# A change to a kernel

A Trainium2 kernel in raw Bass. Each change is traced through the code before it is run; then its result is given, and at the end why.

## The inputs

From the reference program:

~~~python
kernel_name = 'mk_gnn_resnorm_d2_gnn_r8_2a0757'
~~~

The reference program's inputs, by name, type and shape:

~~~text
x: float32 [12500, 128]
src: int32 [200000]
dst: int32 [200000]
edge_attr_128: float32 [200000, 128]
L0_gnn_W_l: float32 [128, 128]
L0_gnn_W_r: float32 [128, 128]
L0_gnn_att: float32 [4, 32]
L0_gnn_bias: float32 [128]
L0_gnn_ln_gamma: float32 [128]
L0_gnn_ln_beta: float32 [128]
L1_gnn_W1: float32 [128, 128]
L1_gnn_b1: float32 [128]
L1_gnn_W2: float32 [128, 128]
L1_gnn_b2: float32 [128]
~~~

## The kernel

This version passes the check below. Parts that the changes do not touch are left out, as marked.

~~~python
from contextlib import ExitStack
import concourse.bass as bass
from concourse import mybir
F32 = mybir.dt.float32
I32 = mybir.dt.int32
ALU = mybir.AluOpType
ACT = mybir.ActivationFunctionType
AX = mybir.AxisListType
P = 128
D = 128
H = 4
C = D // H
T = 8
G = P * T
U = 4
UP = 10
R = 5
HC = C + 1
WC = H * HC + H
NA = 48
# ... lines 21 to 25 left out
EXTRA = 0
LAST = 2
REAL = 12500
SPAN = 2 * P
# ... lines 30 to 32 left out
class Group:
# ... lines 34 to 37 left out
    def times(self, a, b=0):
        return a * self.c + b if self.j is None else self.j * (self.u * a) + (a * self.c + b)
# ... lines 40 to 42 left out
    def at_least(self, n):
        return self.j is not None or self.c >= n
# ... lines 45 to 54 left out
def sweep(eng, groups, step, ends=None, layer=0, back=1):
# ... lines 56 to 67 left out
def walk(eng, tag, groups, step, back, extra=0, wants=()):
# ... lines 69 to 95 left out
def wait_alone(eng, waits, sem, value):
    eng.wait_ge(sem, value)
    eng.sem_inc(waits, 1)
class Chain:
    def __init__(self, eng, sem):
        self.eng, self.sem, self.base, self.n = eng, sem, 0, 0
    def at(self, base, n=0):
        self.base, self.n = base, n
    def mark(self, ins):
        self.n += 1
        ins.then_inc(self.sem, 1)
    def link(self, ins):
        self.mark(ins)
        self.eng.wait_ge(self.sem, self.base + self.n)
def build(nc, a, out, edges, groups, blocks):
    nodes, real = blocks * P, REAL
# ... lines 112 to 116 left out
    with ctx:
# ... lines 118 to 123 left out
        sums_table = nc.dram_tensor("sums_table", (nodes + P, WC), F32, kind="Internal").ap()
# ... lines 125 to 128 left out
        iota_i = sb("iota_i", [P, P], I32)
        node_row = sb("node_row", [P, P])
        ids_i = sb("ids_i", [P, blocks], I32)
        node_id = sb("node_id", [P, blocks])
# ... lines 133 to 135 left out
        att_col = sb("att_col", [P, 1])
        att_heads = sb("att_heads", [P, NA])
        first_row = sb("first_row", [1, P])
# ... lines 139 to 144 left out
        ends_i = sb("ends_i", [1, 2 * groups], I32)
        firsts = sb("firsts", [P, groups])
        first_f = sb("first_f", [1, groups])
        ones = sb("ones", [1, P])
        spans = sb("spans", [1, 2 * groups], I32)
        starts = sb("starts", [1, groups + EXTRA + 2], I32)
        spots = groups // U + LAST
        homes = sb("homes", [1, spots + 2], I32)
# ... lines 153 to 156 left out
        dst_near = [sb(f"dst_near{s}", [P, T + 2], I32) for s in range(U)]
        dst_row = [sb(f"dst_row{s}", [P, G + T], I32) for s in range(U)]
# ... lines 159 to 163 left out
        prod = sb("prod", [P, T, D])
        wmsg = [sb(f"wmsg{s}", [P, T, WC]) for s in range(2)]
        win = sb("win", [P, WC])
        dst_big, dst_rel = [sb(f"dst_big{s}", [P, T + 2]) for s in range(2)], sb("dst_rel", [P, T])
# ... lines 168 to 174 left out
        r_exp, first_node = sb("r_exp", [P, H]), sb("first_node", [P, U])
# ... lines 176 to 193 left out
        firsts_bank = pA[0][:, 0:groups]
# ... lines 195 to 197 left out
        def S(name):
            if name not in sems:
                sems[name] = nc.alloc_semaphore(name)
            return sems[name]
# ... lines 202 to 233 left out
        with nc.Block() as block:
            @block.sync
            def _(sp):
                for t, n in ((w_lr[:, 0:D], "W_l"), (w_lr[:, DW:DW + D], "W_r")):
                    sp.dma_start(t, a[n]).then_inc(S("products_in"), 16)
                def load(q):
                    if q.at_least(2 * R):
                        sp.wait_ge(S("x_taken"), q.times(1, 1 - 2 * R))
                    s = q.c % (2 * R)
                    sp.dma_start(ring_x[s], x_pair[q.times(1)]).then_inc(S(f"x_in{s}"), 16)
                def store(q):
# ... lines 245 to 247 left out
                    if s == R - 1:
                        sp.wait_ge(S("xr_ready"), q.times(1, 1))
                        sp.dma_start(xr_rows[:, bass.ds(q.times(1, 1 - R), R), :], xr_of[:, bass.ds(q.times(1, 1 - R), R), :])\
                          .then_inc(S("xr_out"), 16)
                for g in range(AHEAD):
                    sp.dma_start(src_idx[g][:, :], bass.AP(a["src"].tensor, g * G, [[T, P], [1, T]]))\
                      .then_inc(S(f"src_in0{g}"), 16)
                node_loop(sp, pairs, [(load, 0), (store, 7)])
            @block.gpsimd
            def _(pool):
# ... lines 258 to 261 left out
                pool.iota(iota_i[:, :], pattern=[[1, P]], base=0, channel_multiplier=0).then_inc(S("iota_ready"), 1)
                pool.iota(ids_i[:, :], pattern=[[P, blocks]], base=0, channel_multiplier=1)\
                    .then_inc(S("iota_ready"), 1)
                def add_linear(q):
                    pool.wait_ge(S("self_summed"), q.times(1, 1))
                    e_of = e_self_pair[:, q.times(1)]
                    pool.tensor_tensor(e_of, e_of, ring_w[q.c % R][:, :, D:DW], ALU.add).then_inc(S("e_made"), 1)
                node_loop(pool, pairs, [(add_linear, 0)])
            @block.tensor
            def _(pe):
                pe.wait_ge(S("ident_ready"), 1)
                def across(q):
                    pe.wait_ge(S(f"x_in{q.c % (2 * R)}"), q.use(16, 16, 2 * R))
                    if q.at_least(2):
# ... lines 276 to 280 left out
                def product(q):
                    pe.wait_ge(S("xT_ready"), q.times(1, 1))
                    if not q.at_least(1):
                        pe.wait_ge(S("products_in"), 32)
                        pe.wait_ge(S("linear_ready"), 1)
                    if q.at_least(2):
                        pe.wait_ge(S("xr_ready"), q.times(1, -1))
                        pe.wait_ge(S("self_added"), q.times(1, -1))
                    for b in range(2):
# ... lines 290 to 298 stand in the diff
                act.dma_start(att_col[:, :], a["att"].rearrange("(p o) -> p o", o=1)).then_inc(S("att_in"), 16)
                act.preload_act_table_set("natural_log_exp_and_others")
                act.wait_ge(S("eps_made"), 1)
                act.activation(warm[:, :], eps[:, :], ACT.Copy).then_inc(S("act_ready"), 1)
                ends = a["dst"][1:1 + groups * G].rearrange("(o g e) -> o g e", o=1, e=G)
                end_of = ends_i[:, :].rearrange("o (g k) -> o g k", k=2)
# ... lines 305 to 312 stand in the diff
                    n = min(P, nodes - first)
                    act.dma_start(x1_table[first:first + n, :], win[0:n, 0:D]).then_inc(S("pad_out"), 16)
                def copy_xT(q):
# ... lines 316 to 319 left out
                def copy_out(q):
                    s = q.c % R
                    act.wait_ge(S("lr_ready"), q.times(1, 1))
                    if q.at_least(R):
# ... lines 324 to 330 left out
                act.wait_ge(S("pad_out"), 16 + 16 * -(-(nodes - real) // P))
            @block.vector
            def _(v):
                done = 0
                def link(ins):
                    nonlocal done
                    done += 1
                    ins.then_inc(S("node_chain"), 1)
                    v.wait_ge(S("node_chain"), done)
                v.memset(eps[:, :], EPS).then_inc(S("eps_made"), 1)
                v.memset(win[:, :], 0.0).then_inc(S("zeros_ready"), 1)
# ... lines 342 to 344 left out
                link(v.tensor_tensor(att_part, w_lr[:, 0:D], att[:, :], ALU.mult))
                link(v.tensor_reduce(w_lr[:, D:DW], att_part.rearrange("p (h c) -> p h c", h=H), AX.X, ALU.add))
                link(v.tensor_scalar(w_lr[:, D:DW], w_lr[:, D:DW], GAT_SLOPE, None, ALU.mult))
                v.sem_inc(S("linear_ready"), 1)
                link(v.tensor_scalar(att[:, :], att[:, :], 1.0 - GAT_SLOPE, None, ALU.mult))
                v.memset(one[:, :], 1.0)
                v.memset(zero[:, :], 0.0)
                v.memset(step_pen[:, :], -BIG)
# ... lines 353 to 401 stand in the diff
                    v.wait_ge(S("xr_ready"), n)
                    r = lr_bank[q.c % 2][:, :, DW:DW + D]
                    v.tensor_tensor(h_self, ring_w[q.c % R][:, :, 0:D], r, ALU.add).then_inc(S("self_added"), 1)
                    v.wait_ge(S("self_added"), n)
                    v.scalar_tensor_tensor(h_self, h_self, 0.0, two(att), ALU.max, ALU.mult).then_inc(S("self_weighed"), 1)
                def sum_self(q):
# ... lines 408 to 427 stand in the diff
            if "xl" in tables:
                for s in range(R):
                    eng.wait_ge(S(f"xl_out{s}"), 16 * (pairs // R))
# ... lines 431 to 439 left out
        def sums_of(k0, k1):
            return msets[:, k0:k1, at_sums:at_sums + 2 * WC].rearrange("p f (b k) -> p f b k", b=2)
# ... lines 442 to 446 left out
        def at_rows(table, eng, start, width):
            at = eng.snap(start, min_val=0, max_val=nodes - SPAN)
            return bass.AP(table.tensor, at * width, [[2 * width, P], [1, 2 * width]])
# ... lines 450 to 454 left out
        def merge_phase(g):
            return 0 if not g.at_least(1) else (g.c - 1) % U + 1
# ... lines 457 to 460 left out
        clear = -(-((blocks + 1) * P) // (groups // U))
        def left_over(eng, tag, body, left, size, span=None):
            n, n16 = eng.alloc_register(f"{tag}_n"), eng.alloc_register(f"{tag}_n16")
            if span is None:
                span = [eng.alloc_register(f"{tag}_start"), eng.alloc_register(f"{tag}_count")]
                eng.load(span, left)
# ... lines 467 to 481 left out
        def load_sums(act, start, k, landed):
            act.dma_start(piece(k, at_sums, 2 * WC), at_rows(sums_table, act, start, WC)).then_inc(S(landed), 16)
# ... lines 484 to 530 left out
        def variances(v, k0, k1, tag, n):
# ... lines 532 to 539 left out
            v.tensor_scalar(st[:, :, :, 8], st[:, :, :, 7], EPS, None, ALU.add).then_inc(S(f"{tag}_var_eps"), 1)
# ... lines 541 to 543 left out
        def refine(v, k0, k1, tag, n):
# ... lines 545 to 547 left out
            v.tensor_tensor(square, guess, guess, ALU.mult).then_inc(S(f"{tag}_square"), 1)
            v.wait_ge(S(f"{tag}_square"), n)
            v.scalar_tensor_tensor(square, square, -0.5, st[:, :, :, 8], ALU.mult, ALU.mult).then_inc(S(f"{tag}_error"), 1)
            v.wait_ge(S(f"{tag}_error"), n)
            v.scalar_tensor_tensor(guess, square, 1.5, guess, ALU.add, ALU.mult).then_inc(S(f"{tag}_root"), 1)
            v.wait_ge(S(f"{tag}_root"), n)
            return v.scalar_tensor_tensor(st[:, :, :, 10], st[:, :, :, 6], -1.0, guess, ALU.mult, ALU.mult)
        def by_gamma(v, k):
            return v.tensor_tensor(in_two(piece(k, at_norm)), in_two(sum_bank[k]), two(gamma), ALU.mult)
        def load_group(sp, g):
            s = g.c % U
            sp.wait_ge(S("dst_taken0"), g.times(1, 1))
            sp.dma_start(dst_near[s][:, :], bass.AP(a["dst"].tensor, g.times(G), [[T, P], [1, T + 2]]))\
              .then_inc(S(f"near_in0{s}"), 16)
            sp.dma_start(dst_row[s][:, 0:G + 2], bass.AP(a["dst"].tensor, g.times(G), [[0, P], [1, G + 2]]))\
              .then_inc(S(f"row_in0{s}"), 16)
        def load_sources(sp, g):
            s = g.c % U
            sp.wait_ge(S("src_taken0"), g.times(1, 2))
            sp.dma_start(src_idx[s][:, :], bass.AP(a["src"].tensor, g.times(G), [[T, P], [1, T]]))\
              .then_inc(S(f"src_in0{s}"), 16)
        with nc.Block() as block:
            @block.sync
            def _(sp):
                base, n, n_more, home = (sp.alloc_register(r) for r in ("sp_base", "sp_n", "sp_n_more", "sp_home"))
                sp.reg_mov(n_more, 0)
                def window(first):
                    rows_at = sp.snap(first, min_val=0, max_val=nodes - 1)
                    return bass.AP(xr_table.tensor, rows_at * D, [[D, P], [1, D]])
                def step(g, near):
                    if g.j is None and g.c >= groups:
                        return
                    if merge_phase(g) == 3:
                        m = merge_of(g)
                        sp.load([home], homes[0:1, bass.ds(m.times(1), 1)])
                        wait_alone(sp, sp_waits, S("e_out"), 16)
                        wait_alone(sp, sp_waits, S("m_residual"), m.times(1, 1))
                        load_rows(sp, home, 0, "m_rows_in")
# ... lines 586 to 588 left out
                    if not g.at_least(1):
# ... lines 590 to 594 left out
                        sp.reg_add(n_more, n_more, 1)
                        wait_alone(sp, sp_waits, S("xr_more_used"), sp.snap(n_more, min_val=1, max_val=1 << 20))
                        sp.dma_start(xr_more[:, :], window(base)).then_inc(S("xr_more_in"), 16)
# ... lines 598 to 603 stand in the diff
                for k in range(LAST):
                    load_rows(sp, last_homes[k], 1 + k, "last_rows_in")
                for s in range(BACK):
                    sp.wait_ge(S(f"rows_free0{s}"), groups // U + 1)
                    sp.dma_start(src_idx[s][:, :], bass.AP(a["src"].tensor, s * G, [[T, P], [1, T]]))\
                      .then_inc(S(f"src_in1{s}"), 16)
            @block.gpsimd
            def _(pool):
                tables_stored(pool, ("xl",))
                with pool.Fori(0, groups // U) as j:
                    for s in range(U):
                        wait_alone(pool, pool_waits, S(f"src_in0{s}"), j * 16 + 16)
                        wait_alone(pool, pool_waits, S(f"rows_free0{s}"), j + 1)
                        for t in range(T):
                            pool.indirect_dma_start(rows[s][:, t, 0:DW], None, xl_table[:, :],
                                                    bass.IndirectOffsetOnAxis(ap=src_idx[s][:, t:t + 1], axis=0))\
                                .then_inc(S(f"gathered0{s}"), 16)
            @block.tensor
            def _(pe):
# ... lines 623 to 627 left out
                pe.sem_inc(S("xr_more_used"), 1)
                pe.sem_inc(S("node_more_used"), 1)
                pe.sem_inc(S("edge_more_used"), 1)
                pe.sem_inc(S("m_residual"), 1)
                def sources(g):
                    s, h = g.c % U, ph[0]
                    wait_alone(pe, pe_waits, S(f"gathered0{s}"), g.use(16 * T, 16 * T))
                    if g.at_least(1):
# ... lines 636 to 639 left out
                def targets(g, span):
# ... lines 641 to 645 left out
                    def further():
# ... lines 647 to 652 left out
                        pe.sem_inc(S("node_more_used"), 1)
# ... lines 654 to 667 left out
                def turn_pens(g):
                    pe.wait_ge(S("pens_made"), g.times(1, 1))
                    pe.transpose(pens_across[:, 0:P], pen_first[g.c % 2][:, T - 1:T].to_broadcast([P, H]), ident[:, :])
                    return pe.transpose(pens_across[:, P:2 * P], pen_last[g.c % 2][:, 0:1].to_broadcast([P, H]), ident[:, :])
                def sum_up(g, span):
                    w = wmsg[g.c % 2]
                    def visit(k):
                        pe.reg_add(n_win, n_win, 1)
                        for t in range(T):
                            ins = pe.matmul(pA[k][:, 0:WC], edge_of[k][:, t, :], w[:, t, :],
                                            start=(t == 0), stop=(t == T - 1))
                        return ins
                    def further():
# ... lines 681 to 684 left out
                        pe.sem_inc(S("summed"), 1)
# ... lines 686 to 689 left out
                    if not (g.j is None and g.c + 2 >= groups):
                        ins = turn_pens(g + 2)
                    ins.then_inc(S("summed"), 1)
                def pick_last(g):
                    wait_alone(pe, pe_waits, S("win_ready"), count(n_win))
                    pe.matmul(pick, last_node[:, g.c % U:g.c % U + 1], win[:, :], start=True, stop=True)\
# ... lines 696 to 706 left out
                def step(g, near):
                    more = not (g.j is None and g.c >= groups)
                    beyond = not (g.j is None and g.c + 1 >= groups)
                    if not g.at_least(1):
# ... lines 711 to 716 stand in the diff
                    if more:
                        pe.wait_ge(S("run_ready"), g.times(1, 1))
                        run_h = by_head(run)
# ... lines 720 to 730 left out
                    if g.at_least(1):
# ... lines 732 to 734 left out
                    if not g.at_least(1):
                        turn_pens(g + 1).then_inc(S("first_turned"), 1)
                    if g.at_least(1):
# ... lines 738 to 740 left out
                sweep(pe, groups, step, spans)
            @block.scalar
            def _(act):
                n, n_win, n_out, node = (act.alloc_register(r) for r in ("act_n", "act_n_win", "act_n_out", "act_node"))
                act.reg_mov(n_win, 0)
                act.reg_mov(n_out, 0)
# ... lines 747 to 753 stand in the diff
                    act.dma_start(t[:, :], a[of]).then_inc(S("late_in"), 16)
                act.dma_start(b1[:, :], a["b1"].rearrange("(p o) -> p o", o=1)).then_inc(S("late_in"), 16)
                act.dma_start(e_table.rearrange("(q p b) h -> p q (b h)", p=P, b=2),
                              e_self[:, :, :].rearrange("p (q b) h -> p q (b h)", b=2)).then_inc(S("e_out"), 16)
                def merge_load(m):
                    wait_alone(act, act_waits, S("win_out"), count(n_out) + 16)
                    load_sums(act, home, 0, "m_sums_in")
                def next_home(m):
                    act.load([home], homes[0:1, bass.ds(m.times(1, 1), 1)])
# ... lines 763 to 768 left out
                def merge_out(m, k, start):
                    act.wait_ge(S("m_b_offset"), m.times(1, 1))
                    act.wait_ge(S("x1_out"), m.times(16, 16))
# ... lines 772 to 780 stand in the diff
                        act.wait_ge(S("h_ready"), g.times(2, half + 1))
                        act.activation(relu_h[0][:, k:k + 4, :], h, ACT.Relu, scale=1.0 - GAT_SLOPE)\
                           .then_inc(S("relu_ready"), 1)
# ... lines 784 to 786 left out
                def keep(g, span, between):
                    def visit(k):
# ... lines 789 to 791 left out
                        act.wait_ge(S("win_out"), count(n_out))
                        act.activation(win[:, :], pA[k][:, 0:WC], ACT.Copy).then_inc(S("win_ready"), 1)
                        if k == 0 and not (g.j is None and g.c + 2 >= groups):
# ... lines 795 to 798 left out
                        at = act.snap(node, min_val=0, max_val=nodes - 1)
                        act.dma_start(bass.AP(sums_table.tensor, at * WC, [[WC, P], [1, WC]]), win[:, :])\
                           .then_inc(S("win_out"), 16)
# ... lines 802 to 808 left out
                def exponentials(g):
# ... lines 810 to 812 left out
                    act.activation(heads[:, :, :, C], shifted[:, :, 0:T].rearrange("p h t -> p t h"), ACT.Exp)
                    act.activation(r_exp[:, :], shifted[:, :, T], ACT.Exp).then_inc(S("weights_ready"), 1)
                def enlarge(g):
                    act.wait_ge(S(f"near_in0{g.c % U}"), g.use(16, 16))
                    act.activation(dst_big[g.c % 2][:, :], dst_near[g.c % U][:, :], ACT.Copy, scale=BIG).then_inc(S("big_made"), 1)
                def distance(g):
# ... lines 819 to 821 left out
                    if g.at_least(2):
                        act.wait_ge(S("h_ready"), g.times(2, -2))
                    ids = dst_row[s][:, 1:1 + G].rearrange("n (p t) -> n p t", t=T)
                    act.activation(in_tiles(node_of[g.c % 2][:, :]), ids, ACT.Abs, scale=-1.0, bias=first_node[:, s:s + 1])\
# ... lines 826 to 830 left out
                def step(g, near):
                    later = not (g.j is None and g.c + 2 >= groups)
                    if not g.at_least(1):
                        for first in (g, g + 1):
                            enlarge(first)
                            distance(first)
                            node_one_hot(first)
# ... lines 838 to 844 left out
                    if not (g.j is None and g.c + 1 >= groups):
# ... lines 846 to 848 left out
                    def exp_now():
                        if not (g.j is None and g.c >= groups):
# ... lines 851 to 857 left out
                    if g.at_least(1):
                        keep(g + -1, near(g + -1), exp_now)
                    else:
# ... lines 861 to 866 stand in the diff
                    if merge_phase(g) == 4:
                        merge_out(merge_of(g), 0, home)
                        next_home(merge_of(g))
                sweep(act, groups, step, spans)
                last_homes = act_last[:] = [act.alloc_register(f"act_home{k}") for k in range(LAST)]
                act.load(last_homes, homes[0:1, spots - LAST:spots])
                act.reg_add(n_out, n_out, 16)
                wait_alone(act, act_waits, S("win_out"), count(n_out))
# ... lines 875 to 877 left out
            def _(v):
# ... lines 879 to 883 left out
                for s in range(U):
                    v.sem_inc(S(f"rows_free0{s}"), 1)
                v.sem_inc(S("dst_taken0"), U)
                v.sem_inc(S("src_taken0"), U)
# ... lines 888 to 897 stand in the diff
                    first, ids = first_node[:, s:s + 1], dst_row[s][:, 1:1 + G].rearrange("n (p t) -> n p t", t=T)
                    def further():
                        v.reg_add(n_hide, n_hide, 1)
                        wait_alone(v, v_waits, S("node_of_made"), g.times(1, 1))
                        wait_alone(v, v_waits, S("node_more_used"), count(n_hide))
                        v.tensor_scalar(first, first, float(P), None, ALU.add).then_inc(S("more_chain"), 1)
                        v.wait_ge(S("more_chain"), count(n_hide))
                        v.tensor_scalar(in_tiles(node_more), ids, first, None, ALU.is_equal).then_inc(S("node_more_made"), 1)
# ... lines 906 to 908 left out
                    v.tensor_tensor(last_node[:, s:s + 1], first, dst_row[s][:, G:G + 1], ALU.is_equal)
                def prepare(g):
                    big = dst_big[g.c % 2]
                    v.wait_ge(S("big_made"), g.times(1, 1))
                    v.tensor_tensor(by_head(step_pen)[:, :, 1:T], big[:, 1:T].unsqueeze(1).to_broadcast([P, H, T - 1]),
                                    big[:, 2:T + 1].unsqueeze(1).to_broadcast([P, H, T - 1]), ALU.subtract)\
                     .then_inc(S("src_taken0"), 1)
                    v.tensor_scalar(pen_first[g.c % 2][:, :], big[:, 1:T + 1], big[:, 0:1], -1.0, ALU.subtract, ALU.mult)
                    v.tensor_scalar(pen_last[g.c % 2][:, :], big[:, 1:T + 1], big[:, T + 1:T + 2], None, ALU.subtract)
                    v.tensor_tensor(is_last[g.c % 2][:, :], big[:, 1:T + 1], big[:, 2:T + 2], ALU.not_equal)\
                     .then_inc(S("pens_made"), 1)
                def maxima(g):
# ... lines 921 to 923 left out
                    v.tensor_tensor(by_head(logit), by_head(products), linear, ALU.add).then_inc(S("logits_made"), 1)
                    v.wait_ge(S("logits_made"), g.times(1, 1))
                    soft.link(v.tensor_tensor_scan(fwd[:, :], step_pen[:, 0:H * T], logit, -BIG,
                                                   ALU.add, ALU.max))
                    v.tensor_tensor_scan(run[:, ::-1], step_pen[:, :0:-1], fwd[:, ::-1], -BIG,
                                         ALU.add, ALU.max).then_inc(S("run_ready"), 1)
                def weigh(g):
# ... lines 931 to 933 left out
                    v.tensor_tensor(heads[:, :, :, 0:C], rows[s][:, :, 0:D].rearrange("p t (h c) -> p t h c", h=H),
                                    weights.rearrange("p h t -> p t h").unsqueeze(3).to_broadcast([P, T, H, C]), ALU.mult)\
                     .then_inc(S(f"rows_free0{s}"), 1)
                def carry(g):
                    if g.at_least(1):
# ... lines 939 to 941 left out
                        v.tensor_tensor(by(carried), by(pick), r_exp[0:1, :].unsqueeze(2).to_broadcast([1, H, HC]),
                                        ALU.mult).then_inc(S("carried_made"), 1)
                        v.wait_ge(S("carried_made"), g.times(1, 1))
                        v.tensor_tensor(first_message, first_message, carried[:, 0:H * HC], ALU.add)
                def across(g):
# ... lines 947 to 949 left out
                    v.tensor_tensor_scan(carry_f[:, 1:P + 1], row_pen[:, 0, :], pT1[0:H, 0:P], carry_f[:, 0:1],
                                         ALU.add, ALU.max)
                    v.tensor_tensor_scan(carry_b[:, P - 1::-1], row_pen[:, 1, ::-1], pT1[0:H, 2 * P - 1:P - 1:-1],
# ... lines 953 to 959 stand in the diff
                                                        near_row.unsqueeze(1).to_broadcast([P, T, P]), ALU.is_equal)
                    def further():
                        v.reg_add(n_sum, n_sum, 1)
# ... lines 963 to 965 left out
                        v.tensor_scalar(dst_rel[:, :], dst_rel[:, :], -float(P), None, ALU.add)\
# ... lines 967 to 970 left out
                def shift(g):
                    w = wmsg[g.c % 2]
                    v.wait_ge(S("carry_back"), g.times(1, 1))
                    v.tensor_tensor(from_f[:, :, :], back[:, 0:H].unsqueeze(2).to_broadcast([P, H, T]),
                                    pen_first[g.c % 2][:, :].unsqueeze(1).to_broadcast([P, H, T]), ALU.add)
                    soft.link(v.tensor_tensor(from_b[:, :, :], back[:, H:2 * H].unsqueeze(2).to_broadcast([P, H, T]),
                                              pen_last[g.c % 2][:, :].unsqueeze(1).to_broadcast([P, H, T]), ALU.add))
                    soft.link(v.tensor_tensor(top[:, :, :], from_f[:, :, :], by_head(run), ALU.max))
                    soft.link(v.tensor_tensor(top[:, :, :], top[:, :, :], from_b[:, :, :], ALU.max))
                    v.tensor_tensor(w[:, :, H * HC:WC], top[:, :, :].rearrange("p h t -> p t h"),
                                    is_last[g.c % 2][:, :].unsqueeze(2).to_broadcast([P, T, H]), ALU.mult)
                    v.tensor_tensor(shifted[:, :, T], from_f[:, :, 0], top[:, :, 0], ALU.subtract)
                    v.tensor_tensor(shifted[:, :, 0:T], by_head(logit), top[:, :, :], ALU.subtract)\
# ... lines 984 to 986 left out
                merging = Chain(v, S("merge_chain"))
# ... lines 988 to 1010 left out
                def clear_neighbours(m):
                    n = (blocks + 1) * P - m.c * clear if m.j is None else clear
                    v.tensor_copy(neigh_t[:, bass.ds(m.times(clear), min(n, clear))], zero[:, :].to_broadcast([P, min(n, clear)]))
                def step(g, near):
                    last = g + -1
                    more = not (g.j is None and g.c >= groups)
                    if not g.at_least(1):
# ... lines 1018 to 1023 stand in the diff
                    if not (g.j is None and g.c + 1 >= groups):
                        further_one_hots(g + 1, near(g + 1))
                    if g.at_least(1):
# ... lines 1027 to 1029 left out
                    if not (g.j is None and g.c + 2 >= groups):
                        first_of(g + 2)
                    if g.at_least(1):
                        edge_one_hot(last, near(last))
                    if not (g.j is None and g.c + 1 >= groups):
# ... lines 1035 to 1055 left out
                sweep(v, groups, step, spans)
                v.wait_ge(S("last_rows_in"), 48 * LAST)
                for f in range(LAST):
                    v.tensor_tensor(in_two(piece(1 + f, at_norm)), in_two(piece(1 + f, at_x)), two(bias), ALU.add)
                for f in range(LAST):
                    v.tensor_tensor(in_two(piece(1 + f, at_out)), in_two(piece(1 + f, at_x)), two(beta), ALU.add)
# ... lines 1062 to 1070 left out
        with nc.Block() as block:
# ... lines 1072 to 1080 left out
            def _(act):
# ... lines 1082 to 1087 left out
                for f in range(LAST):
                    wait_alone(act, act_waits, S("last_made"), 1 + f)
                    wait_alone(act, act_waits, S("x1_out"), 16 * (spots - LAST + 1 + f))
                    act.dma_start(at_rows(x1_table, act, act_last[f], D), piece(1 + f, at_out)).then_inc(S("x1_out"), 16)
                wait_alone(act, act_waits, S("x1_out"), 16 * spots + 16)
                n64 = act.alloc_register("act_n64")
                act.reg_mov(n64, 64)
                def rest_scales(start, n, n16):
# ... lines 1096 to 1099 left out
                    act.sem_inc(S("rest_ready"), 1)
# ... lines 1101 to 1113 left out
            def _(v):
# ... lines 1115 to 1149 left out
                def rest_steps(start, n, n16):
                    links = [0]
                    def link(ins):
                        links[0] += 1
                        ins.then_inc(S(f"rest_link{links[0]}"), 1)
                        wait_alone(v, v_waits, S(f"rest_link{links[0]}"), n())
                    wait_alone(v, v_waits, S("rest_ready"), n())
                    link(weights_in(v, 0, 1, link))
                    v.sem_inc(S("rest_exp_in"), 1)
# ... lines 1159 to 1188 left out
        with nc.Block() as block:
            @block.sync
            def _(sp):
                sp.dma_start(dst_all, bass.AP(a["dst"].tensor, 1, [[T, P], [G, groups], [1, T]])).then_inc(S("dsts_in"), 16)
# ... lines 1193 to 1195 left out
                def load(g, parts=P):
                    s = g.c % U
                    sp.wait_ge(S("neigh_summed"), g.times(1, 1))
                    if g.at_least(BACK):
                        sp.dma_start(src_idx[s][:, :], bass.AP(a["src"].tensor, g.times(G), [[T, P], [1, T]]))\
                          .then_inc(S(f"src_in1{s}"), 16)
                    src = bass.AP(a["edge_attr"].tensor, g.times(G * D), [[T * D, parts], [1, T * D]])
                    sp.dma_start(attr[s][0:parts].rearrange("p t d -> p (t d)"), src).then_inc(S(f"attr_in{s}"), 16)
# ... lines 1204 to 1226 left out
            def _(pe):
                n, n_sum = pe.alloc_register("pe1_n"), pe.alloc_register("pe1_n_sum")
                pe.reg_mov(n_sum, 0)
                pe.sem_inc(S("neigh_summed"), U)
# ... lines 1231 to 1236 left out
                pe.sem_inc(S("x1_used"), U)
                pe.sem_inc(S("z_made"), 2)
# ... lines 1239 to 1283 left out
            def _(act):
                act.sem_inc(S("normed"), 1)
                act.sem_inc(S("rows_out"), 32)
# ... lines 1287 to 1317 left out
                act.sem_inc(S("left_done"), 1)
                def finish_left(start, n, n16):
# ... lines 1320 to 1329 left out
                    act.sem_inc(S("left_done"), 1)
                left_over(act, "act1l", finish_left, left, P)
            @block.vector
            def _(v):
# ... lines 1334 to 1336 left out
                v.sem_inc(S("added"), U)
                v.sem_inc(S("hT_made"), 1)
                v.sem_inc(S("act_made"), 1)
# ... lines 1340 to 1354 left out
                def mark_further(g, span):
                    def further():
                        v.reg_add(n_sum, n_sum, 1)
                        v.reg_add(at, at, P)
                        v.tensor_scalar(rel_more, rel_more, -float(P), None, ALU.add).then_inc(S("rel_more"), 1)
# ... lines 1360 to 1362 left out
                        v.tensor_tensor(nodes_from(at), nodes_from(at), more_bank, ALU.add).then_inc(S("more_added"), 1)
# ... lines 1364 to 1368 left out
                def add(g, span):
# ... lines 1370 to 1373 left out
                def hidden(of, start, ready):
                    v.scalar_tensor_tensor(of, across_bank, 2.0, nodes_from(start), ALU.mult, ALU.add).then_inc(S(ready), 1)
                def leaky_of(of, ready):
                    v.scalar_tensor_tensor(of, of, MLP_SLOPE, z_bank, ALU.mult, ALU.max).then_inc(S(ready), 1)
# ... lines 1378 to 1428 left out
def kernel(**inputs):
# ... lines 1430 to 1433 left out
    src, dst = np.asarray(inputs["src"]), np.asarray(inputs["dst"])
    n, edges = x.shape[0], src.shape[0]
    blocks = -(-(n + 1) // (2 * UP * P)) * 2 * UP
    groups = -(-edges // (U * G)) * U
# ... lines 1438 to 1457 left out
~~~

## The check

Each version is built for the chip and then run in the instruction-level simulator with its race detector on. The run must end, and the outputs must be finite and agree with the reference within bounds. A version can fail by a data race, a semaphore race, a deadlock, NaN or inf, wrong values, a read of memory that it has not written, or a refusal by the build. The simulator fills memory that was never written with NaN and refuses most reads of bytes that still belong to an earlier tile.

## Change 1, to the kernel above

~~~diff
--- before.py
+++ after.py
@@ -290,9 +290,10 @@
                         ins = pe.matmul(lr_bank[q.c % 2][:, b, 0:DW + D], ring_a[q.c % R][:, b, :], w_lr[:, :],
                                         start=True, stop=True)
                     ins.then_inc(S("lr_ready"), 1)
+                    if q.j is None and q.c == 2:
+                        pe.wait_ge(S("first_ready"), 1)
+                        pe.matmul(firsts_bank, ones[:, :], first_f[:, :], start=True, stop=True).then_inc(S("first_spread"), 1)
                 node_loop(pe, pairs, [(across, 0), (product, 1)])
-                pe.wait_ge(S("first_ready"), 1)
-                pe.matmul(firsts_bank, ones[:, :], first_f[:, :], start=True, stop=True).then_inc(S("first_spread"), 1)
             @block.scalar
             def _(act):
                 act.dma_start(att[:, :], a["att"].partition_broadcast(P)).then_inc(S("att_in"), 16)
@@ -305,8 +306,6 @@
                 with nc.allow_non_contiguous_dma(reason="one number of each group"):
                     act.dma_start(end_of[:, :, 0:1], ends[:, :, 0:1]).then_inc(S("ends_in"), 16)
                     act.dma_start(end_of[:, 0:groups - 1, 1:2], ends[:, 0:groups - 1, G - 1:G]).then_inc(S("ends_in"), 16)
-                    act.dma_start(end_of[:, groups - 1:groups, 1:2],
-                                  a["dst"][edges:edges + 1].rearrange("(o g e) -> o g e", o=1, e=1)).then_inc(S("ends_in"), 16)
                 act.wait_ge(S("zeros_ready"), 1)
                 act.dma_start(xr_table[nodes:nodes + P, :], win[:, 0:D]).then_inc(S("pad_out"), 16)
                 for first in range(real, nodes, P):
@@ -353,49 +352,21 @@
                 v.memset(carried[:, :], 0.0)
                 v.memset(carry_f[:, :], -BIG)
                 v.memset(carry_b[:, :], -BIG)
-                def numbers_of_nodes():
-                    v.wait_ge(S("iota_ready"), 2)
-                    v.tensor_copy(node_row[:, :], iota_i[:, :])
-                    link(v.tensor_copy(node_id[:, :], ids_i[:, :]))
-                    link(v.tensor_scalar(first_row[:, :], node_row[0:1, :], 0.0, None, ALU.is_equal))
-                def spans_of_groups():
-                    v.wait_ge(S("ends_in"), 48)
-                    pair_of = [t[:, :].rearrange("o (g k) -> o g k", k=2) for t in (ends_i, spans)]
-                    link(v.tensor_copy(spans[:, :], ends_i[:, :]))
-                    v.memset(ones[:, :], 1.0)
-                    v.tensor_copy(first_f[:, :], pair_of[0][:, :, 0]).then_inc(S("first_ready"), 1)
-                    link(v.tensor_tensor(pair_of[1][:, :, 1], pair_of[0][:, :, 1], pair_of[0][:, :, 0], ALU.subtract))
-                    link(v.tensor_scalar(pair_of[1][:, :, 1], pair_of[1][:, :, 1], 7, None, ALU.arith_shift_right))
-                def starts_of_steps():
-                    passed, limits, step_on = (prod[:, :, :].rearrange("p t d -> p (t d)")[0:1, k:k + groups + EXTRA] for k in (0, 256, 512))
-                    v.memset(limits, -float(real))
-                    v.memset(step_on, -float(P))
-                    link(v.memset(starts[:, 0:1], 0))
-                    link(v.tensor_scalar(limits[:, 0:groups - 1], first_f[:, 1:groups], -1.0, None, ALU.mult))
-                    link(v.tensor_tensor_scan(passed, step_on, limits, 0.0, ALU.add, ALU.max))
-                    v.tensor_scalar(starts[:, 1:groups + EXTRA], passed[:, 0:groups + EXTRA - 1], -float(nodes - P), -1.0,
-                                    ALU.max, ALU.mult)
-                    rest = starts[:, groups + EXTRA + 1:groups + EXTRA + 2]
-                    link(v.tensor_scalar(rest, passed[:, groups + EXTRA - 1:groups + EXTRA], float(real + P - 1), None, ALU.add))
-                    link(v.tensor_scalar(rest, rest, 7, None, ALU.arith_shift_right))
-                    link(v.tensor_scalar(starts[:, groups + EXTRA:groups + EXTRA + 1], passed[:, groups + EXTRA - 1:groups + EXTRA],
-                                         -1.0, None, ALU.mult))
-                def homes_of_merges():
-                    passed, limits, step_on = (prod[:, :, :].rearrange("p t d -> p (t d)")[0:1, k:k + spots] for k in (768, 832, 896))
-                    v.memset(limits, -float(real))
-                    v.memset(step_on, -float(SPAN))
-                    link(v.memset(homes[:, 0:1], 0))
-                    link(v.tensor_scalar(limits[:, 0:groups // U], first_f[:, 0:groups:U], -1.0, None, ALU.mult))
-                    link(v.tensor_tensor_scan(passed, step_on, limits, 0.0, ALU.add, ALU.max))
-                    v.tensor_scalar(homes[:, 1:spots], passed[:, 0:spots - 1], -float(nodes - SPAN), -1.0, ALU.max, ALU.mult)
-                    rest = homes[:, spots + 1:spots + 2]
-                    link(v.tensor_scalar(rest, passed[:, spots - 1:spots], float(real + SPAN - 1), None, ALU.add))
-                    link(v.tensor_scalar(rest, rest, 8, None, ALU.arith_shift_right))
-                    link(v.tensor_scalar(homes[:, spots:spots + 1], passed[:, spots - 1:spots], -1.0, None, ALU.mult))
-                def columns_of_heads():
-                    link(v.memset(att_heads[:, :], 0.0))
-                    for h in range(H):
-                        link(v.tensor_copy(att_heads[C * h:C * (h + 1), h:h + 1], att_col[C * h:C * (h + 1), :]))
+                v.wait_ge(S("iota_ready"), 2)
+                v.tensor_copy(node_row[:, :], iota_i[:, :])
+                link(v.tensor_copy(node_id[:, :], ids_i[:, :]))
+                link(v.tensor_scalar(first_row[:, :], node_row[0:1, :], 0.0, None, ALU.is_equal))
+                v.wait_ge(S("ends_in"), 32)
+                pair_of = [t[:, :].rearrange("o (g k) -> o g k", k=2) for t in (ends_i, spans)]
+                v.memset(ends_i[:, 0:1], 0)
+                v.memset(ends_i[:, 2 * groups - 1:2 * groups], real - 1)
+                link(v.scalar_tensor_tensor(pair_of[0][:, 1:groups, 0], pair_of[0][:, 0:groups - 1, 1], 1.0, pair_of[0][:, 1:groups, 0],
+                                            ALU.add, ALU.min))
+                link(v.tensor_copy(spans[:, :], ends_i[:, :]))
+                v.memset(ones[:, :], 1.0)
+                v.tensor_copy(first_f[:, :], pair_of[0][:, :, 0]).then_inc(S("first_ready"), 1)
+                link(v.tensor_tensor(pair_of[1][:, :, 1], pair_of[0][:, :, 1], pair_of[0][:, :, 0], ALU.subtract))
+                link(v.tensor_scalar(pair_of[1][:, :, 1], pair_of[1][:, :, 1], 7, None, ALU.arith_shift_right))
                 def hidden_self(q):
                     n = q.times(1, 1)
                     h_self = ring_d[q.c % R]
@@ -408,20 +379,11 @@
                     v.wait_ge(S("self_weighed"), q.times(1, 1))
                     v.tensor_reduce(e_self_pair[:, q.times(1)], heads_of(ring_d[q.c % R]), AX.X, ALU.add)\
                      .then_inc(S("self_summed"), 1)
-                    if q.j is None and q.c == 0:
-                        numbers_of_nodes()
-                    if q.j is None and q.c == 2:
-                        spans_of_groups()
                     if q.j is None and q.c == 4:
-                        starts_of_steps()
-                    if q.j is None and q.c == 6:
-                        homes_of_merges()
-                    if q.j is None and q.c == 7:
-                        columns_of_heads()
+                        v.wait_ge(S("first_spread"), 1)
+                        v.tensor_copy(firsts[:, :], firsts_bank)
                 node_loop(v, pairs, [(hidden_self, 0), (sum_self, 1)])
                 v.wait_ge(S("e_made"), pairs)
-                v.wait_ge(S("first_spread"), 1)
-                v.tensor_copy(firsts[:, :], firsts_bank)
         def tables_stored(eng, tables):
             if "xr" in tables:
                 eng.wait_ge(S("xr_out"), 16 * (pairs // R))
@@ -598,6 +560,8 @@
                     further_windows(sp, n, span, further)
                     if not (g.j is None and g.c + AHEAD >= groups):
                         load_sources(sp, g + AHEAD)
+                    if not g.at_least(1):
+                        sp.wait_ge(S("homes_made"), 1)
                 sweep(sp, groups, step, spans)
                 last_homes = [sp.alloc_register(f"sp_home{k}") for k in range(LAST)]
                 sp.load(last_homes, homes[0:1, spots - LAST:spots])
@@ -711,6 +675,7 @@
                         turn_pens(g).then_inc(S("first_turned"), 1)
                         sources(g)
                         targets(g, near(g))
+                        pe.wait_ge(S("heads_made"), 1)
                         attend(g)
                     if beyond:
                         sources(g + 1)
@@ -747,7 +712,6 @@
                 count = lambda r: act.snap(r, min_val=1, max_val=1 << 20)
                 home = act.alloc_register("act_home")
                 act.sem_inc(S("x1_out"), 16)
-                act.load([home], homes[0:1, 0:1])
                 for t, of in ((bias, "bias"), (gamma, "gamma"), (beta, "beta"), (b2, "b2")):
                     act.dma_start(t[:, :], a[of].partition_broadcast(P)).then_inc(S("late_in"), 16)
                 for t, of in ((w1, "W1"), (w2, "W2")):
@@ -772,9 +736,11 @@
                     scaled(act, k, piece(k, at_out), out_of_bank[k]).then_inc(S("m_b_normed"), 1)
                     wait_alone(act, act_waits, S("m_b_normed"), m.times(1, 1))
                     act.dma_start(at_rows(x1_table, act, start, D), piece(k, at_out)).then_inc(S("x1_out"), 16)
-                zeros = bass.AP(sums_table.tensor, 0, [[WC, P], [P * WC, blocks + 1], [1, WC]])
-                act.dma_start(zeros, win[:, :].unsqueeze(1).to_broadcast([P, blocks + 1, WC]))\
-                   .then_inc(S("win_out"), 16)
+                for first in range(real, nodes + P, P):
+                    n_pad = min(P, nodes + P - first)
+                    act.dma_start(sums_table[first:first + n_pad, :], win[0:n_pad, :]).then_inc(S("sums_padded"), 16)
+                act.wait_ge(S("sums_padded"), 16 * -(-(nodes + P - real) // P))
+                act.sem_inc(S("win_out"), 16)
                 def relu(g):
                     for half, k in enumerate(range(0, T, 4)):
                         h = ph[0][:, k:k + 4, :]
@@ -861,6 +827,8 @@
                         exp_now()
                         act.wait_ge(S("first_turned"), 2)
                         take_pens()
+                        act.wait_ge(S("homes_made"), 1)
+                        act.load([home], homes[0:1, 0:1])
                     if later:
                         node_one_hot(g + 2)
                         enlarge(g + 2)
@@ -888,10 +856,42 @@
                 soft = Chain(v, S("soft_chain"))
                 v.tensor_copy(near_row, node_row[:, :]).then_inc(S("near_row_made"), 1)
                 v.wait_ge(S("near_row_made"), 1)
+                def constants_of_layers():
+                    head = Chain(v, S("head_chain"))
+                    link = head.link
+                    link(v.memset(att_heads[:, :], 0.0))
+                    for h in range(H):
+                        link(v.tensor_copy(att_heads[C * h:C * (h + 1), h:h + 1], att_col[C * h:C * (h + 1), :]))
+                    v.sem_inc(S("heads_made"), 1)
+                    passed, limits, step_on = (prod[:, :, :].rearrange("p t d -> p (t d)")[0:1, k:k + spots] for k in (768, 832, 896))
+                    v.memset(limits, -float(real))
+                    v.memset(step_on, -float(SPAN))
+                    link(v.memset(homes[:, 0:1], 0))
+                    link(v.tensor_scalar(limits[:, 0:groups // U], first_f[:, 0:groups:U], -1.0, None, ALU.mult))
+                    link(v.tensor_tensor_scan(passed, step_on, limits, 0.0, ALU.add, ALU.max))
+                    v.tensor_scalar(homes[:, 1:spots], passed[:, 0:spots - 1], -float(nodes - SPAN), -1.0, ALU.max, ALU.mult)
+                    rest = homes[:, spots + 1:spots + 2]
+                    link(v.tensor_scalar(rest, passed[:, spots - 1:spots], float(real + SPAN - 1), None, ALU.add))
+                    link(v.tensor_scalar(rest, rest, 8, None, ALU.arith_shift_right))
+                    link(v.tensor_scalar(homes[:, spots:spots + 1], passed[:, spots - 1:spots], -1.0, None, ALU.mult))
+                    v.sem_inc(S("homes_made"), 1)
+                    passed, limits, step_on = (prod[:, :, :].rearrange("p t d -> p (t d)")[0:1, k:k + groups + EXTRA] for k in (0, 256, 512))
+                    v.memset(limits, -float(real))
+                    v.memset(step_on, -float(P))
+                    link(v.memset(starts[:, 0:1], 0))
+                    link(v.tensor_scalar(limits[:, 0:groups - 1], first_f[:, 1:groups], -1.0, None, ALU.mult))
+                    link(v.tensor_tensor_scan(passed, step_on, limits, 0.0, ALU.add, ALU.max))
+                    v.tensor_scalar(starts[:, 1:groups + EXTRA], passed[:, 0:groups + EXTRA - 1], -float(nodes - P), -1.0,
+                                    ALU.max, ALU.mult)
+                    rest = starts[:, groups + EXTRA + 1:groups + EXTRA + 2]
+                    link(v.tensor_scalar(rest, passed[:, groups + EXTRA - 1:groups + EXTRA], float(real + P - 1), None, ALU.add))
+                    link(v.tensor_scalar(rest, rest, 7, None, ALU.arith_shift_right))
+                    link(v.tensor_scalar(starts[:, groups + EXTRA:groups + EXTRA + 1], passed[:, groups + EXTRA - 1:groups + EXTRA],
+                                         -1.0, None, ALU.mult))
                 def first_of(g):
                     s = g.c % U
                     v.wait_ge(S(f"row_in0{s}"), g.use(16, 16))
-                    v.tensor_tensor(first_node[:, s:s + 1], node_id[:, 0:1], dst_row[s][:, 1:2], ALU.add)\
+                    v.tensor_tensor(first_node[:, s:s + 1], node_id[:, 0:1], firsts[:, bass.ds(g.times(1), 1)], ALU.add)\
                      .then_inc(S("first_made"), 1)
                 def further_one_hots(g, span):
                     s = g.c % U
@@ -953,7 +953,7 @@
                                          -BIG, ALU.add, ALU.max).then_inc(S("carry_ready"), 1)
                 def edge_one_hot(g, span):
                     s = g.c % U
-                    v.tensor_tensor(dst_rel[:, :], dst_near[s][:, 1:T + 1], dst_row[s][:, 1:2].to_broadcast([P, T]),
+                    v.tensor_tensor(dst_rel[:, :], dst_near[s][:, 1:T + 1], firsts[:, bass.ds(g.times(1), 1)].to_broadcast([P, T]),
                                     ALU.subtract).then_inc(S("dst_taken0"), 1)
                     wait_alone(v, v_waits, S("dst_taken0"), g.times(1, U + 1))
                     one_hot = lambda k: v.tensor_tensor(edge_of[k][:, :, :], dst_rel[:, :].unsqueeze(2).to_broadcast([P, T, P]),
@@ -1018,6 +1018,7 @@
                         prepare(g)
                         first_of(g)
                         first_of(g + 1)
+                        constants_of_layers()
                         further_one_hots(g, near(g))
                     if more:
                         maxima(g)
~~~

### Trace

1. Hunks in order.
   - PE: the `firsts_bank` (`pA[0]`) matmul moves from after `node_loop` to inside `product` at `q.c == 2`.
   - Scalar: the third `ends_in` DMA goes.
   - Vector, block one: node numbers and spans run before the loop. `ends_i` gets two memsets and one `scalar_tensor_tensor`. The `firsts` copy moves to `q.c == 4`.
   - SP and PE: first-step waits on `homes_made` and `heads_made`.
   - Scalar: the initial `home` load moves into step 0. The zeroing of all of `sums_table` becomes zeroing from row `real` on.
   - Vector, block two: `constants_of_layers` builds `att_heads`, `homes`, `starts`. `first_of` and `edge_one_hot` read `firsts` in place of `dst_row`.

2. Does the early spread deadlock? Vector passes `iota_ready` 2 and `ends_in` 32, then increments `first_ready`, all before `node_loop`. The Scalar DMAs behind `ends_in` wait only on `eps_made` before them, which Vector gives first. PE waits in `product(2)`. Vector waits for `first_spread` in `sum_self(4)`, and `product(2)` needs nothing from pair 4. The old Vector hooks ran up to `q.c == 7` with the same stage delays (0, 1), so pairs 2 and 4 are peeled on both engines. No cycle.

3. Is `pA[0]` free at pair 2? The bank layout (lines 176 to 193) is left out. In the old place the last two pairs could still be read from `lr_bank`, with only `first_ready` waited, so `pA[0]` shares no bank with live `lr_bank` data. Sharing with the transpose banks cannot be excluded from the printed lines. No finding rests on it.

4. `ends_i`. Two DMAs give 32, the full count, so both have landed. The memset at index 0 overwrites landed data. Index `2*groups-1` no longer has a DMA and is written by the second memset. The `scalar_tensor_tensor` reads indices 1, 3, ..., 2·groups-3 and 2, 4, ..., and writes the even ones in place at equal positions, so no element is read after another element's write. Inputs start on partition 0. The following `tensor_copy` reads the memset bytes too; Vector is strict FIFO by the Trainium skill's ScalarE/VectorE/GpSimdE queue rule in "PSUM — Partial Sum Buffer", and the link waits for the later instruction.

5. Meaning of the new firsts: first[0] = 0, first[g] = min(last[g-1]+1, first dst of g). A shared node gives last[g-1]; a gap makes the window begin right after the earlier group. `spans`, the SP windows, `first_node` and `dst_rel` all use the same number, so one-hots agree. The last end `real-1` can only add windows that contain zeros. The carry depends on `pen_first` from true `dst`, which is untouched. Values stay right, and the union of all windows finally covers rows 0 to `real-1`.

6. `firsts[:, bass.ds(g.times(1), 1)]`: `first_of(g + 2)` is guarded by `g.c + 2 >= groups`, so the index stays below `groups`. `firsts` is written in block one by Vector and read by Vector in block two. The mixed int32/fp32 inputs already existed in `first_of`. Legal.

7. Constants. `Chain(v, S("head_chain"))` has a fresh base. `constants_of_layers` has no outside wait, and `att_col` landed before. The scratch pieces of `prod` lie at 0, 256, 512 and 768, 832, 896; a reader of `prod` elsewhere in block two is not printed. `homes_made` follows a waited link, so all of `homes` is complete.

8. Do the new waits close a cycle? PE's `targets(0)` may need `node_more_made`, which Vector makes in `further_one_hots(0)`, after constants that wait on nobody. SP may stall in `further`, which again ends at Vector and PE. Scalar waits for `homes_made` after `first_turned` 2; PE turns pens without needing `home`. The first `homes` read on SP is at phase 3, g = 3. No deadlock.

9. Zeroing counts. `blocks = -(-(12501)//2560)*20` = 100, `nodes` = 12800, table rows 12928. The loop starts at 12500, 12628, 12756, 12884 with 128, 128, 128, 44 rows. That is 4 DMAs, 64, and the wait is 16·ceil(428/128) = 64. Then `sem_inc(win_out, 16)` keeps the old starting value. Good.

10. Who writes rows 0 to 12499 before the first read? Only `keep`, window by window. The reader is `load_sums(act, home, ...)`, reaching `at_rows` with `[[2*width, P], [1, 2*width]]`: 256 rows from `home`. `home` starts as `homes[0]` = 0. Merge 0 does exist: SP at g = 3 waits `m_residual` at `m.times(1, 1)`, which PE's initial increment satisfies, and Scalar's `x1_out` wait is met by its initial 16.

11. Which rows exist by then? `keep(g + -1)` runs in step g. After step 1 the table holds first[0]+128 rows at least, step 2 reaches first[1]+128, step 3 first[2]+128. The edge count is 200000, by the inputs. The `prod` pieces for `spots` are 64 apart, so groups ≤ 248 and there are at most about 20 edges a node. `SPAN` = 256 for each `U` = 4 groups suggests about 64 nodes a group. Then step 1 has rows 0 to 127, step 2 0 to 191, step 3 about 0 to 255. The read wants 0 to 255.

12. The phase of `merge_load` is in left-out lines. `merge_out` is phase 4 and SP's residual rows are phase 3, so a sums load at phase 1 or 2 is the natural place. There rows 192 to 255 or 128 to 255 are untouched, where the old DMA had put zeros. At phase 3 the edge is within a few rows.

13. Later merges: `homes[1]` = min(256, first[0]) = 0, `homes[2]` = min(256, first[4]). Merge m reads up to about first[4m-4]+256, close to first[4m], while `keep(4m)` has written to first[4m]+128. Covered with slack at 64 nodes a group. The last ones end in the padded rows. Only merge 0 is exposed.

14. Effect: merge 0 reads never-written DRAM, filled with NaN. Merge 1, also at home 0, would overwrite merge 0's rows of `x1_table`, but the NaN has appeared on the way.

15. Weighing. Semaphores, counts and window arithmetic hold. The riskiest access is merge 0's 256-row read of `sums_table`, no longer zeroed below row 12500; step 12 makes it likely, not certain, since the load's phase is unseen. The bank of step 3 is a smaller unknown. The forecast is a failure by NaN on the way, with a pass possible if the load sits late enough.

Verdict before the run: it produces NaN or inf (chance of passing: 40 in 100).

### Result

The version deadlocked.

~~~text
DeadlockException: Deadlock detected!
simulate(): machine quiescent with 12 timeline(s) still parked — deadlock:
  Core 0: DVE waits for SP, SP waits for DVE.
  The program has branches, so an instruction said to be still to come may never run.
  Core 0: DVE is stuck at I-3527 (TensorTensor, kernel.py:894): row_in01 (Sem155) is 0 and must be >= 16. SP I-1237 (DMACopy, kernel.py:524) would add 16, but comes 7 instructions after I-1214, where SP is stuck; 1 more instruction would add to it.
  Core 0: SP is stuck at I-1214 (RegisterMove, just before kernel.py:60): homes_made (Sem153) is 0 and must be >= 1. DVE I-3554 (EventSemaphore, just before kernel.py:879) would add 1, but comes 16 instructions after I-3527, where DVE is stuck.
  Core 0: ACT is stuck at I-2807 (Activation, kernel.py:783): near_in01 (Sem154) is 0 and must be >= 16. SP I-1236 (DMACopy, kernel.p
~~~

## Trying a fix

The message names two waits that close a ring. SP stands at the new wait for `homes_made` at the end of step 0; DVE stands in `first_of` on `row_in01`, which is 0 and needs 16. SP's DMACopy I-1237 would supply it, 7 instructions past its stop at I-1214. DVE's `homes_made` increment comes 16 instructions past I-3527, because `first_of(g + 1)` precedes `constants_of_layers()`. Group 1's rows thus wait on `homes`, and `homes` waits on those rows. ACT, stuck on `near_in01`, follows; its entry is cut off. Step 8 missed the `first_of(g + 1)` wait. A repair must produce `homes` before DVE waits on group 1. Moving the call ahead of `prepare(g)` does this and leaves the three new waits as they are.

~~~diff
--- before.py
+++ after.py
@@ -1016,8 +1016,8 @@
                     more = not (g.j is None and g.c >= groups)
                     if not g.at_least(1):
+                        constants_of_layers()
                         prepare(g)
                         first_of(g)
                         first_of(g + 1)
-                        constants_of_layers()
                         further_one_hots(g, near(g))
                     if more:
~~~

`constants_of_layers` waits only on its own chain, so `heads_made` and `homes_made` now arrive before DVE needs anything of step 0; SP can go on to group 1's loads, which also frees ACT. No count or space changes. The hidden risk is step 14: merge 0 may read rows of `sums_table` that are no longer zeroed, and its load's place is not printed. That keeps the forecast near even. Chance of passing: 52 in 100.

The patched version produced NaN or inf.

~~~text
NonfiniteError: sums_table has 34816 nan elements, 100%
~~~

### A second try, on top of the first

The run shows the first ring gone: the version now gets as far as reading `sums_table`, so the fault that the deadlock hid appears. It is step 14's, at an earlier moment than steps 11 and 12 assumed. `WC` is 4*33 + 4 = 136, and 34816 = 256*136 is exactly one `at_rows` read of `SPAN` rows. All of it is NaN, so likely `merge_load` reads at home 0 before the first `keep` has stored anything. The change set this off by zeroing only from `real` on. Merge 0 needs zeros in rows 0 to 255. Later merges stand on rows that `keep` has stored, as step 13 reckons. So the padding loop has to cover `SPAN` rows at the start as well, and its wait must count them.

~~~diff
--- before.py
+++ after.py
@@ -737,8 +737,8 @@
                     wait_alone(act, act_waits, S("m_b_normed"), m.times(1, 1))
                     act.dma_start(at_rows(x1_table, act, start, D), piece(k, at_out)).then_inc(S("x1_out"), 16)
-                for first in range(real, nodes + P, P):
+                for first in [*range(0, SPAN, P), *range(real, nodes + P, P)]:
                     n_pad = min(P, nodes + P - first)
                     act.dma_start(sums_table[first:first + n_pad, :], win[0:n_pad, :]).then_inc(S("sums_padded"), 16)
-                act.wait_ge(S("sums_padded"), 16 * -(-(nodes + P - real) // P))
+                act.wait_ge(S("sums_padded"), 16 * (SPAN // P) + 16 * -(-(nodes + P - real) // P))
                 act.sem_inc(S("win_out"), 16)
                 def relu(g):
~~~

Two full DMAs of 128 rows join the four, so the wait rises from 64 to 96, exactly what six DMAs give. ACT passes it before `win_out` gets its 16 and before any `keep`, so the zeros cannot land over a stored window. Merge 0 reads zeros, as before the change. What remains is a later merge with a span ahead of its windows, about 64 rows of slack by step 13, or a further hidden fault. Chance of passing: 80 in 100.

The patched version passed the check.

Both runs bear out their patches: moving the call ended the deadlock, and zeroing the first `SPAN` rows ended the NaN, though no chip ran it. The patch cures both faults and clears 256 rows of the dropped zeroing again, with two DMAs. "A repair must produce `homes` before DVE waits on group 1" is too strong: SP's wait could stand ahead of its phase 3 `homes` load. "Merge 0 needs zeros in rows 0 to 255" is too strong as well: by step 14 merge 1 writes the same rows of `x1_table` again, so the second patch makes merge 0's read defined, and the outputs need not rest on its zeros. Step 13 reckons about 128 rows of slack, not 64; about 64 remain, at its 64 nodes a group, where a merge loads before that step's `keep`. The call of `merge_load` stands in left-out lines; that it reads before the first `keep` has stored is inferred from the 100% of NaN in the message.

## Why change 1 failed

Each queue runs its waits in program order, by the code and the message. Before the change `homes` was made in the earlier block, so no wait on it stood among the group loads. A chip would hang too, since engines synchronise only through semaphores, by the Trainium skill's page "Trainium Architecture — The Big Picture". The second rule: a DMA that loads from a float DRAM table, as `load_sums` does, needs every row that it takes written first; the old full zeroing supplied that.

The trace in hindsight. Step 8 went wrong: it concluded "No deadlock" from "constants that wait on nobody", looking inside the function only, and step 15 repeated it with "Semaphores, counts and window arithmetic hold". Step 7's "has no outside wait" is true of the function but not of its place in the queue. The lines to read were the two `first_of` calls just ahead of the call and the wait at the head of `first_of`. Listing SP's new wait beside its load of group 1 would have raised the question of which comes first.

Steps 10, 12 and 14 foresaw the second fault, and the verdict of NaN named it, though not the failure that came first. Step 12, on step 11's counts of rows after each step, took part of the span as written by then; the run found all of it NaN. Step 13's judgement that only merge 0 is exposed agrees with the pass of the patched version, but it counted `keep(4m)` as stored before merge m reads, which the run contradicts for merge 0.

To carry over. When a change adds a wait on one queue or moves the matching increment, list what the incrementing engine waits for before that increment, including the calls just ahead of it, and check that none of those things depends, directly or through other queues, on what the waiting queue does after its wait. When it drops a clearing, check that each read finds every row that it takes already written.
